# A change to a kernel

A Trainium2 kernel in Tile for eight cores. Each change is traced through the code before it is run; then its result is given, and at the end why.

## The inputs

From the reference program:

~~~python
kernel_name = 'mk_macaron_d1_jaxref_r8_437aff'
~~~

The reference program's inputs, by name, type and shape, before any split over the cores:

~~~text
L0_attn_x: bfloat16 [16, 256, 128]
L0_attn_W_in: bfloat16 [128, 512]
L0_attn_conv_w: bfloat16 [4, 1, 256]
L0_attn_conv_b: bfloat16 [256]
L0_attn_W_x: bfloat16 [256, 96]
L0_attn_W_dt: bfloat16 [64, 256]
L0_attn_b_dt: bfloat16 [256]
L0_attn_A_log: bfloat16 [256, 16]
L0_attn_D: bfloat16 [256]
L0_attn_W_out: bfloat16 [256, 128]
L0_ffn_gate_w: bfloat16 [128, 64]
L0_ffn_gate_b: bfloat16 [64]
L0_ffn_w1: bfloat16 [64, 128, 512]
L0_ffn_b1: bfloat16 [64, 512]
L0_ffn_w2: bfloat16 [64, 512, 128]
L0_ffn_b2: bfloat16 [64, 128]
~~~

## The kernel

This version passes the check below. Parts that the changes do not touch are left out, as marked.

~~~python
from concourse import mybir
import concourse.bass as bass
F32 = mybir.dt.float32
BF = mybir.dt.bfloat16
F16 = mybir.dt.float16
I32 = mybir.dt.int32
U32 = mybir.dt.uint32
A = mybir.AluOpType
AF = mybir.ActivationFunctionType
AX = mybir.AxisListType
RG = [list(range(8))]
LNEXP, GELU = "natural_log_exp_and_others", "gelu_and_others"
R8 = ("core_a", "core_b", "hbm")
def input_shard_spec():
    return {
        "L0_attn_x": (R8, None, None),
        "L0_ffn_w1": (R8, None, None),
        "L0_ffn_b1": (R8, None),
        "L0_ffn_w2": (R8, None, None),
        "L0_ffn_b2": (R8, None),
    }
class K:
    def __init__(self, tc, ins, outs):
        self.tc, self.nc, self.ins, self.outs = tc, tc.nc, ins, outs
    def load(self):
        nc, ins, p = self.nc, self.ins, self.p
        T = lambda shape, dt, name: p.tile(shape, dt, name=name)
# ... lines 28 to 44 left out
        nc.scalar.dma_start(out=self.gw[:], in_=ins["L0_ffn_gate_w"][:, :])
        nc.scalar.dma_start(out=rows[:, 0:64], in_=ins["L0_ffn_gate_b"][:].unsqueeze(0))
        q.dma_start(out=self.b1[:], in_=ins["L0_ffn_b1"][:, :])
        q.dma_start(out=rows[:, 64:1088], in_=ins["L0_attn_conv_w"].rearrange("k o c -> o (k c)"))
        q.dma_start(out=rows[:, 1088:1344], in_=ins["L0_attn_conv_b"][:].unsqueeze(0))
        q.dma_start(out=self.w1[:], in_=ins["L0_ffn_w1"].rearrange("e d h -> d e h"))
        for h in range(2):
            self.load_w2(q, h)
        q.dma_start(out=self.b2[:], in_=ins["L0_ffn_b2"][:, :])
        q.dma_start(out=self.win[:], in_=ins["L0_attn_W_in"][:, :])
    def load_w2(self, q, h):
        q.dma_start(out=self.w2[:, 4 * h:4 * h + 4].rearrange("p e k d -> p e (k d)"),
                    in_=self.ins["L0_ffn_w2"].rearrange("e (p k) d -> p e (k d)", k=4)[:, 4 * h:4 * h + 4])
    def load_rest(self, q):
        ins = self.ins
        q.dma_start(out=self.wx[:], in_=ins["L0_attn_W_x"].rearrange("(m p) c -> p m c", p=128))
        q.dma_start(out=self.wdt[:], in_=ins["L0_attn_W_dt"][:, :])
        q.dma_start(out=self.bdt[:], in_=ins["L0_attn_b_dt"][:].unsqueeze(0))
        q.dma_start(out=self.alog[:], in_=ins["L0_attn_A_log"].rearrange("(m p) n -> p m n", p=128))
        q.dma_start(out=self.dvec[:], in_=ins["L0_attn_D"].rearrange("(m p) -> p m", p=128))
        q.dma_start(out=self.wout[:], in_=ins["L0_attn_W_out"].rearrange("(m p) d -> p m d", p=128))
    def consts(self):
        nc, p = self.nc, self.p
        V, G, S = nc.vector, nc.gpsimd, nc.scalar
        T = lambda shape, dt, name: p.tile(shape, dt, name=name)
        io = lambda t, pat, base=0, cm=0: G.iota(t, pat, base=base, channel_multiplier=cm, allow_small_or_imprecise_dtypes=True)
        S.preload_act_table_set(LNEXP)
        vf = self.vf = T([128, 128], F32, "c_vf")
        io(vf[:], [[1, 128]], 0, -1)
# ... lines 74 to 77 left out
        self.idb = T([128, 128], BF, "idb")
# ... lines 79 to 85 left out
        E = V
# ... lines 87 to 110 left out
        io(self.c64[:], [[0, 8], [1, 64]])
        self.iot = T([128, 512], F16, "iot")
        io(self.iot[:], [[1, 512]])
        self.tokoff = T([128, 8, 4], F32, "tokoff")
        io(self.tokoff[:], [[512, 8], [0, 4]])
# ... lines 116 to 119 left out
        self.shf = T([128, 128], BF, "shf")
        G.tensor_scalar(self.shf[:], df[:], 8.0, None, A.is_equal)
        self.dmx = T([128, 128], BF, "dmx")
        G.tensor_tensor(self.dmx[:], self.idb[:], self.shf[:], A.subtract)
        self.c2 = T([128, 512], BF, "c2")
        G.tensor_tensor(self.c2[:].rearrange("p (e c) -> p e c", e=8), self.c64[:].rearrange("p (e c) -> p e c", e=8),
                        em[:].unsqueeze(2).broadcast_to([128, 8, 64]), A.add)
        self.df, self.dfi = df, dfi
        sk = T([32, 32], F32, "c_sk")
        io(sk[:], [[2, 4], [8, 4], [1, 2]], 0, -1)
        self.s32 = T([32, 32], BF, "s32")
        G.tensor_scalar(self.s32[:], sk[:], 0.0, None, A.is_equal)
        for tb in self.tb[0] + self.tb[1]:
            G.memset(tb[:, :, 134:136], 0.0)
        G.memset(self.g[:], 0.0)
    def consts2(self):
        nc, p = self.nc, self.p
        V, G, S = nc.vector, nc.gpsimd, nc.scalar
        T = lambda shape, dt, name: p.tile(shape, dt, name=name)
        V.tensor_single_scalar(self.dfi[:], self.dfi[:], 7, A.bitwise_and)
        same = T([128, 128], F32, "c_same")
        V.tensor_scalar(same[:], self.dfi[:], 0.0, None, A.is_equal)
        self.mex = T([128, 128], BF, "mex")
        V.scalar_tensor_tensor(self.mex[:], self.df[:], 0.0, same[:], A.is_gt, A.mult)
    def consts_sel(self, a):
        p, S = self.p, self.nc.scalar
        T = lambda shape, dt, name: p.tile(shape, dt, name=name)
        if a == 0:
            self.sel8 = T([8, 512], BF, "sel8")
            S.activation(self.sel8[:].rearrange("p (e c) -> p e c", e=8), self.idb[0:8, 0:8].unsqueeze(2).broadcast_to([8, 8, 64]), AF.Copy)
            self.sel32 = T([32, 4, 512], BF, "sel32")
        for j in (2 * a, 2 * a + 1):
            S.activation(self.sel32[:, j, :].rearrange("p (x c) -> p x c", x=8), self.s32[:, 8 * j:8 * j + 8].unsqueeze(2).broadcast_to([32, 8, 64]), AF.Copy)
    def consts3(self):
        nc, p = self.nc, self.p
        V, G, S = nc.vector, nc.gpsimd, nc.scalar
        T = lambda shape, dt, name: p.tile(shape, dt, name=name)
        V.tensor_scalar(self.dz[:], self.dz[:], self.tf[:, 3:4], None, A.add)
        pid = V.partition_id()
        self.eown = T([128, 8], F32, "eown")
        V.tensor_copy(self.eown[:], self.dz[:, bass.ds(pid * 8, 8)])
    def consts_b1(self):
        nc, P, S = self.nc, self.nc.tensor, self.nc.scalar
        ps = self.psb([128, 32])
        for k in range(4):
            P.transpose(ps[:, 8 * k:8 * k + 8], self.b1[:, k::4], self.idb[0:8, 0:8])
        bt = self.w.tile([128, 32], BF, name="b1t")
        S.activation(bt[:], ps[:], AF.Copy)
        ps = self.psb([32, 128])
        P.transpose(ps[:], bt[:], self.idb[:])
        self.b1k = self.p.tile([32, 128], BF, name="b1k")
        S.activation(self.b1k[:], ps[:], AF.Copy)
    def gate_consts(self):
        nc, p = self.nc, self.p
        V = nc.vector
        T = lambda shape, dt, name: p.tile(shape, dt, name=name)
# ... lines 176 to 185 left out
    def consts_mem(self):
        nc, p = self.nc, self.p
        G = nc.gpsimd
        T = lambda shape, dt, name: p.tile(shape, dt, name=name)
        self.idf = T([128, 128], F32, "idf")
        G.tensor_scalar(self.idf[:], self.vf[:], 0.0, None, A.is_equal)
        self.cm = T([128, 128], BF, "cm")
        G.tensor_scalar(self.cm[:], self.idf[:], -1.0 / 128, None, A.add)
    def consts_mem2(self):
        nc, p = self.nc, self.p
        G = nc.gpsimd
        T = lambda shape, dt, name: p.tile(shape, dt, name=name)
        self.dA = [T([128, 4, 256], BF, f"dA{k}") for k in range(4)]
        for t in self.dA:
            G.memset(t[:, :, 0:1], 0.0)
        self.xpad = [T([128, 259], BF, f"xpad{b}") for b in range(2)]
        for t in self.xpad:
            G.memset(t[:, 0:3], 0.0)
    def consts_mem3(self):
        nc, p = self.nc, self.p
        G = nc.gpsimd
        T = lambda shape, dt, name: p.tile(shape, dt, name=name)
        self.uTz = [T([128, 2, 2, 2, 128], BF, f"uTz{b}") for b in range(2)]
        for t in self.uTz:
            G.memset(t[64:128, 0], 0.0)
            G.memset(t[0:64, 1], 0.0)
    def consts_cw(self):
        nc, S = self.nc, self.nc.scalar
        self.cw = []
        for k in range(2):
            ps = self.ps1()
            nc.tensor.matmul(ps[:], self.one1[:, 0:128], self.rows[:, 64 + 512 * k:576 + 512 * k], start=True, stop=True)
            cw = self.w.tile([128, 512], BF, name=f"cw{k}")
            S.activation(cw[:], ps[:], AF.Copy)
            self.cw.append(cw)
    def consts_wk(self):
        nc, p = self.nc, self.p
        G = nc.gpsimd
        T = lambda shape, dt, name: p.tile(shape, dt, name=name)
        self.wk = T([128, 4, 256], BF, "wk")
        for k in range(2):
            G.tensor_tensor(self.wk[:, 2 * k:2 * k + 2, :], self.win[:, 0:256].unsqueeze(1).broadcast_to([128, 2, 256]),
                            self.cw[k][:].rearrange("p (k c) -> p k c", k=2), A.mult)
    def consts_wk2(self):
        nc, p = self.nc, self.p
        G = nc.gpsimd
        T = lambda shape, dt, name: p.tile(shape, dt, name=name)
        self.wxh = T([128, 2, 96], BF, "wxh")
        G.tensor_scalar(self.wxh[:], self.wx[:], 0.5, None, A.mult)
        self.id64 = T([128, 64], BF, "id64")
        G.tensor_tensor(self.id64[:], self.idb[:, 0:64], self.idb[:, 64:128], A.add)
    def consts_wdt(self):
        nc, p = self.nc, self.p
        P, S = nc.tensor, nc.scalar
        self.wxd = p.tile([128, 2, 256], BF, name="wxd")
        ps = self.psb([64, 2, 128])
        for m in range(2):
            P.transpose(ps[:, m, :], self.wx[:, m, 0:64], self.idb[:])
        self.wxt = self.w.tile([64, 2, 128], BF, name="wxt")
        S.activation(self.wxt[:], ps[:], AF.Copy)
    def consts_wdt2(self):
        P, S = self.nc.tensor, self.nc.scalar
        ps = self.ps1()
        for m in range(2):
            P.matmul(ps[:, 256 * m:256 * m + 256], self.wxt[:, m, :], self.wdt[:], start=True, stop=True)
        S.activation(self.wxd[:].rearrange("p m c -> p (m c)"), ps[:], AF.Copy, scale=0.5)
    def consts_out(self):
        nc, p = self.nc, self.p
        G = nc.gpsimd
        T = lambda shape, dt, name: p.tile(shape, dt, name=name)
        dh = T([128, 2], F32, "dh")
        G.tensor_scalar(dh[:], self.dvec[:], 0.5, None, A.mult)
        self.dd = T([128, 2, 128], BF, "dd")
        for m in range(2):
            G.tensor_scalar(self.dd[:, m], self.idb[:], dh[:, m:m + 1], None, A.mult)
        self.woh = T([128, 2, 128], BF, "woh")
        G.tensor_scalar(self.woh[:], self.wout[:], 0.5, None, A.mult)
    def warm(self, n):
        ps = self.psy()
        for _ in range(n):
            self.nc.tensor.matmul(ps[:], self.onesm[:], self.c64[:], start=True, stop=True)
    def const_A(self):
        S, G = self.nc.scalar, self.nc.gpsimd
        self.Am = self.p.tile([128, 2, 16], F32, name="Am")
        S.activation(self.Am[:], self.alog[:], AF.Exp)
        G.tensor_scalar(self.Am[:], self.Am[:], -1.0, None, A.mult)
    def ps1(self):
        return self.pp.tile([128, 512], F32, name="ps1", tag="ps1", bufs=3)
    def psb(self, shape):
        return self.pp.tile(shape, BF, name="psb", tag="ps1", bufs=3)
    def psy(self):
        return self.pp.tile([128, 512], F32, name="psy", tag="psy", bufs=1)
    def ps2(self):
        return self.pp.tile([128, 1024], F32, name="ps2", tag="ps2", bufs=2)
    def route(self, L, b, xrow, lgmm, cc, then=None):
        nc, w = self.nc, self.w
        V, S, G, P = nc.vector, nc.scalar, nc.gpsimd, nc.tensor
        N = f"{L}{b}"
        bn = w.tile([128, 2, 6], F32, name=f"bn{N}")
        mv = w.tile([128, 2, 2], F32, name=f"mv{N}")
        for i in range(2):
            V.bn_stats(bn[:, i, :], xrow(i))
        for i in range(2):
            V.bn_aggr(mv[:, i, :], bn[:, i, :])
        yield
        rstd = w.tile([128, 2], F32, name=f"rstd{N}")
        S.activation(rstd[:], mv[:, :, 1], AF.Ln, bias=self.eps[:])
        S.activation(rstd[:], rstd[:], AF.Exp, scale=-0.5)
        if then:
            then()
        tb = self.tb[L][b]
        xn = lambda E: [E.tensor_scalar(tb[:, i, 0:128], self.rowsb(L, b, i), mv[:, i, 0:1], rstd[:, i:i + 1], A.subtract, A.mult)
                        for i in range(2)]
        if L == 0:
            xn(G)
        lg = self.ps1()
        for i in range(2):
            lgmm(i, lg[:, 64 * i:64 * i + 64])
        yield
        lo = w.tile([128, 2, 64], F32, name=f"lo{N}")
        m8 = w.tile([128, 2, 8], F32, name=f"m8{N}")
        for i in range(2):
            V.scalar_tensor_tensor(lo[:, i, :], lg[:, 64 * i:64 * i + 64], rstd[:, i:i + 1], self.gb[:], A.mult, A.add)
        for i in range(2):
            V.max(m8[:, i, :], lo[:, i, :])
        mask = w.tile([128, 2, 64], BF, name=f"mask{N}")
        V.tensor_tensor(mask[:], lo[:], m8[:, :, 2:3].broadcast_to([128, 2, 64]), A.is_ge)
        e3 = w.tile([128, 2, 3], F32, name=f"e3{N}")
        V.tensor_tensor(e3[:], m8[:, :, 0:3], m8[:, :, 0:1].broadcast_to([128, 2, 3]), A.subtract)
        ix = w.tile([128, 2, 8], U32, name=f"ix{N}")
        for i in range(2):
            V.max_index(ix[:, i, :], m8[:, i, :], lo[:, i, :])
        cnt = self.cnt[L][b]
        ps = self.ps1()
        P.matmul(ps[0:64, 0:128], mask[:, 0], self.ule[:], start=True, stop=False)
        P.matmul(ps[0:64, 0:128], mask[:, 1], self.ult[:], start=False, stop=True)
        P.matmul(ps[0:64, 128:256], mask[:, 0], self.ule[:], start=True, stop=False)
        P.matmul(ps[0:64, 128:256], mask[:, 1], self.ule[:], start=False, stop=True)
        yield
        S.activation(e3[:], e3[:], AF.Exp)
        S.activation(cnt[:], ps[0:64, 0:256], AF.Copy)
        self.inc[b] = cc.remote_dma_broadcast_einops(self.md[64 * b:64 * b + 64, :], cnt[:], remote_sem=cc.sems[0],
                                                     rearrange="R (S e) t -> S (R e) t", sizes=dict(S=8))
        if L == 1:
            xn(V)
        V.tensor_copy(tb[:, :, 131:134], ix[:, :, 0:3])
        sm = w.tile([128, 2], F32, name=f"sm{N}")
        yield
        V.reduce_sum(sm[:], e3[:], AX.X)
        V.reciprocal(sm[:], sm[:])
        V.scalar_tensor_tensor(tb[:, :, 128:131], e3[:], 0.5, sm[:].unsqueeze(2).broadcast_to([128, 2, 3]), A.mult, A.mult)
        yield
        self.inc[2 + b] = cc.remote_dma_broadcast_einops(
            self.tbl[:].rearrange("(r b p i) f -> b p r (i f)", r=8, b=2, i=2)[b],
            tb[:].rearrange("p i f -> p (i f)"), remote_sem=cc.sems[1], repeat="R p f -> S p R f")
    def experts(self, L, cc, fill=None):
        fill = fill or {}
        run = lambda k: fill[k]() if k in fill else None
        nc, w, tc = self.nc, self.w, self.tc
        V, S, G, P = nc.vector, nc.scalar, nc.gpsimd, nc.tensor
        md, g, tbl, mdx = self.md, self.g, self.tbl, self.mdx
        self.warm(3)
        run("sel0")
        cc.wait_inc(cc.sems[0], self.inc[0] + self.inc[1], acquire=[md[:]])
        px = self.ps1()
        P.matmul(px[:, 0:1], self.mex[:], md[:, 255:256], start=True, stop=True)
        oh = w.tile([128, 512], BF, name="oh")
        pxs = w.tile([128, 1], F32, name="pxs")
        V.tensor_copy(pxs[:], px[:, 0:1])
        V.tensor_scalar(oh[:], self.c2[:], pxs[:], None, A.is_ge)
        run("eown")
        pd = self.ps1()
        P.matmul(pd[:, 0:256], self.dmx[:], md[:], start=True, stop=True)
        P.matmul(pd[:, 256:257], self.shf[:], md[:, 255:256], start=True, stop=True)
        S.activation(mdx[:, 0:257], pd[:, 0:257], AF.Copy)
        run("sel1")
        self.warm(2)
        cl = w.tile([128, 4], F32, name="cl")
        ct = w.tile([128, 4], F32, name="ct")
        tok = w.tile([128, 4], F32, name="tok")
        toki = w.tile([128, 4], U32, name="toki")
        jk = w.tile([128, 256], BF, name="jk")
        jk2 = w.tile([128, 256], BF, name="jk2")
# ... lines 369 to 375 left out
        for q in range(2):
            V.tensor_scalar(cl[:, 2 * q:2 * q + 2], scs[q][:, :, 256], -1.0, self.ccol[:], A.mult, A.add)
        for jj in range(2):
            S.activation(jk2[:], scs[1][:, jj, 0:256], AF.Sign, scale=-1.0, bias=cl[:, 2 + jj:3 + jj], accum_out=ct[:, 2 + jj:3 + jj])
        run("sgn")
        S.preload_act_table_set(GELU)
        for jj in range(2):
            V.tensor_scalar(jk[:], scs[0][:, jj, 0:256], cl[:, jj:jj + 1], None, A.is_le, A.add, accum_out=ct[:, jj:jj + 1])
            V.tensor_tensor(toki[:, jj:jj + 1], ct[:, jj:jj + 1], scs[0][:, jj, 257:258], A.add)
        V.tensor_scalar(ct[:, 2:4], ct[:, 2:4], 0.5, 128.0, A.mult, A.add)
        V.tensor_tensor(toki[:, 2:4], ct[:, 2:4], scs[1][:, :, 257], A.add)
        for q in range(2):
            V.tensor_tensor(tok[:, 2 * q:2 * q + 2], ct[:, 2 * q:2 * q + 2], scs[q][:, :, 257], A.add)
        tks = w.tile([128, 8, 4], F32, name="tks")
        V.tensor_tensor(tks[:], tok[:].unsqueeze(1).broadcast_to([128, 8, 4]), self.tokoff[:], A.subtract)
        tkr, Y = self.tkr[L], self.Y
        cc.wait_inc(cc.sems[1], self.inc[2] + self.inc[3], acquire=[tbl[:]])
        def gather(j):
            G.indirect_dma_start(out=g[:, j, :], out_offset=None, in_=tbl[:, :],
                                 in_offset=bass.IndirectOffsetOnAxis(ap=toki[:, j:j + 1], axis=0),
                                 bounds_check=4095, oob_is_err=False)
        gather(0)
        i0 = cc.remote_dma_broadcast_einops(tkr[:], tks[:], remote_sem=cc.sems[2], rearrange="R p S j -> S p R j")
        for j in range(1, 4):
            gather(j)
        run("wk")
        cc.wait_inc(cc.sems[2], i0, acquire=[tkr[:]])
        gt = w.tile([128, 4], F32, name="gt")
        gm = w.tile([128, 3], F32, name="gm")
        gTs = {}
        def gcopy(j):
            gTs[j] = w.tile([128, 128], BF, name=f"gT{j}")
            V.tensor_copy(gTs[j][:], tp[:, j, :])
            V.scalar_tensor_tensor(gm[:], g[:, j, 131:134], self.eown[:, 2 * j:2 * j + 1], g[:, j, 128:131], A.is_equal, A.mult,
                                   accum_out=gt[:, j:j + 1])
        hps = [self.ps2() for q in range(2)]
        tp = self.psb([128, 4, 128])
        yps = {}
        def bias1(j):
            P.matmul(hps[j // 2][:, 512 * (j % 2):512 * (j % 2) + 512], self.b1k[:], self.sel32[:, j, :], start=True, stop=False)
        def tr(j):
            P.transpose(tp[:, j, :], g[:, j, 0:128], self.idb[:])
        def mm1(j):
            hp = hps[j // 2][:, 512 * (j % 2):512 * (j % 2) + 512]
            gT = gTs[j]
            for k in range(4):
                for e2 in range(2):
                    P.matmul(hp[:, 128 * k + 64 * e2:128 * k + 64 * e2 + 64], self.w1[:, 2 * j + e2, k::4],
                             gT[:, 64 * e2:64 * e2 + 64], start=False, stop=(k == 3 and e2 == 1))
            hT = w.tile([128, 512], BF, name=f"hT{j}")
            S.activation(hT[:], hp, AF.Gelu)
            yp = (self.psy() if j == 2 else self.ps1())[:, 0:128]
            yps[j] = (hT, yp)
        def bias2(j):
            P.matmul(yps[j][1], self.sel8[:, 128 * j:128 * j + 128], self.b2[:], start=True, stop=False)
        def mm2(j):
            hT, yp = yps[j]
            for e2 in range(2):
                for k in range(4):
                    P.matmul(yp[64 * e2:64 * e2 + 64, :], hT[:, 128 * k + 64 * e2:128 * k + 64 * e2 + 64],
                             self.w2[:, 2 * j + e2, k, :], start=False, stop=(k == 3))
            S.activation(self.ysend[L][:, j, :], yp, AF.Copy, scale=gt[:, j:j + 1])
            self.incy = cc.remote_dma_broadcast_einops(Y[j][:], self.ysend[L][:, j, :], remote_sem=cc.sems[3 + j],
                                                       repeat="R p d -> S p R d")
            run(j)
        ohs = iter([(j, r) for j in range(4) for r in range(8)])
        def onehots(n):
            for _ in range(n):
                j, r = next(ohs)
                V.tensor_scalar(self.W[:, j, r, :], self.iot[:], tkr[:, r, j:j + 1], None, A.is_equal)
        for j in range(4):
            bias1(j)
        self.warm(14)
        tr(0)
        onehots(6)
        gcopy(0)
        mm1(0)
        tr(1)
        onehots(4)
        gcopy(1)
        bias2(0)
        mm1(1)
        tr(2)
        onehots(4)
        gcopy(2)
        mm2(0)
        bias2(1)
        mm1(2)
        tr(3)
        onehots(4)
        gcopy(3)
        onehots(14)
        mm2(1)
        bias2(2)
        mm1(3)
        mm2(2)
        bias2(3)
        mm2(3)
    def wait_y(self, cc, q):
        cc.wait_inc(cc.sems[3 + q], self.incy, acquire=[self.Y[q][:]])
    def wt(self, shape, dt, name):
        return self.w.tile(shape, dt, name=name)
    def m_norm(self, b, mid=None):
        V, S, P = self.nc.vector, self.nc.scalar, self.nc.tensor
        pc = self.ps1()
        P.matmul(pc[:, 0:256], self.cm[:], self.x1b[b][:], start=True, stop=True)
        if mid:
            mid(0)
        sq = self.wt([128, 256], BF, f"sq{b}")
        S.activation(sq[:], pc[:, 0:256], AF.Square)
        P.matmul(pc[:, 256:512], self.onesm[:], sq[:], start=True, stop=True)
        if mid:
            mid(1)
        rs = self.wt([128, 256], F32, f"rs{b}")
        S.activation(rs[:], pc[:, 256:512], AF.Ln, bias=self.eps[:])
        S.activation(rs[:], rs[:], AF.Exp, scale=-0.5)
        self.npc, self.nrs = pc, rs
    def m_xp(self, b):
        self.nc.vector.tensor_tensor(self.xpad[b][:, 3:259], self.npc[:, 0:256], self.nrs[:], A.mult)
    def m_cbias(self, b):
        self.pz = []
        for m in range(2):
            pz = self.ps1()
            self.nc.tensor.matmul(pz[:, 0:256], self.rows[:, 1088 + 128 * m:1216 + 128 * m], self.one1[:], start=True, stop=False)
            self.pz.append(pz)
    def m_conv(self, b, m):
        S, P = self.nc.scalar, self.nc.tensor
        xp = self.xpad[b]
        pz = self.pz[m]
        for k in range(4):
            P.matmul(pz[:, 0:256], self.wk[:, k, 128 * m:128 * m + 128], xp[:, k:k + 256], start=False, stop=(k == 3))
        th = self.wt([128, 256], BF, f"th{m}")
        S.activation(th[:], pz[:, 0:256], AF.Tanh, scale=0.5)
        self.nc.vector.scalar_tensor_tensor(self.h2[b][:, m, :], th[:], 1.0, pz[:, 0:256], A.add, A.mult)
    def m_gate(self, b, m):
        S, P = self.nc.scalar, self.nc.tensor
        pz = self.ps1()
        P.matmul(pz[:, 0:256], self.win[:, 256 + 128 * m:384 + 128 * m], self.xpad[b][:, 3:259], start=True, stop=True)
        th = self.wt([128, 256], BF, f"tg{b}{m}")
        S.activation(th[:], pz[:, 0:256], AF.Tanh, scale=0.5)
        self.nc.vector.scalar_tensor_tensor(self.g2[b][:, m, :], th[:], 1.0, pz[:, 0:256], A.add, A.mult)
    def m_proj(self, b):
        nc = self.nc
        V, S, G, P = nc.vector, nc.scalar, nc.gpsimd, nc.tensor
        h2 = self.h2[b]
        self.pd[b] = [None, None]
        def zdt(m):
            z = self.pd[b][m] = self.ps1()[:, 0:256]
            P.matmul(z, self.bdt[:, 128 * m:128 * m + 128], self.one1[:], start=True, stop=False)
            for k in range(2):
                P.matmul(z, self.wxd[:, k, 128 * m:128 * m + 128], h2[:, k, :], start=False, stop=(k == 1))
        zdt(0)
        self.m_sp(b, 0)
        pb = self.ps1()
        for m in range(2):
            P.matmul(pb[0:16, 0:256], self.wxh[:, m, 80:96], h2[:, m, :], start=(m == 0), stop=(m == 1))
        for tt in range(2):
            for m in range(2):
                P.matmul(pb[:, 256 + 16 * tt:272 + 16 * tt], h2[:, m, 128 * tt:128 * tt + 128], self.wxh[:, m, 64:80], start=(m == 0), stop=(m == 1))
        zdt(1)
        C16 = self.wt([16, 256], BF, f"C16{b}")
        S.activation(C16[:], pb[0:16, 0:256], AF.Copy)
        nc.sync.dma_start(out=self.drc[b][:], in_=C16[:])
        for n0 in (0, 4, 8, 12):
            nc.sync.dma_start(out=self.Cb[b][:, n0:n0 + 4, :].rearrange("p n t -> p (n t)"),
                              in_=self.drc[b][n0:n0 + 4, :].rearrange("n t -> (n t)").unsqueeze(0).broadcast_to([128, 1024]))
        Bt = self.wt([128, 2, 16], BF, f"Bt{b}")
        V.tensor_copy(Bt[:].rearrange("p a n -> p (a n)"), pb[:, 256:288])
        self.Bt[b] = Bt
    def m_diag(self, b, gi):
        G = self.nc.gpsimd
        for tt in range(2):
            G.tensor_tensor(self.Dg[b][:, tt, 4 * gi:4 * gi + 4, :], self.id64[:].unsqueeze(1).broadcast_to([128, 4, 64]),
                            self.Bt[b][:, tt, 4 * gi:4 * gi + 4].unsqueeze(2).broadcast_to([128, 4, 64]), A.mult)
    def m_sp(self, b, m):
        S = self.nc.scalar
        z = self.pd[b][m]
        ab = self.ab[m] = self.wt([128, 256], F32, f"ab{m}")
        S.activation(ab[:], z, AF.Abs)
        S.activation(ab[:], ab[:], AF.Exp, scale=-1.0)
        S.activation(ab[:], ab[:], AF.Ln, bias=1.0)
    def m_dt(self, b, m):
        nc = self.nc
        V, P = nc.vector, nc.tensor
        dt = self.dt[b][:, m, :]
        V.scalar_tensor_tensor(dt, self.pd[b][m], 0.0, self.ab[m][:], A.max, A.add)
        u = self.wt([128, 256], BF, f"u{m}")
        V.scalar_tensor_tensor(u[:], dt, 0.5, self.h2[b][:, m, :], A.mult, A.mult)
        pu = self.pu = self.psb([128, 2, 128])
        for tt in range(2):
            P.transpose(pu[:, tt, :], u[:, 128 * tt:128 * tt + 128], self.idb[:])
    def m_uz(self, b, m, e0, e1):
        V, S = self.nc.vector, self.nc.scalar
        uz, pu = self.uTz[b], self.pu
        for h, e in ((0, e0), (1, e1)):
            o, i = uz[64 * h:64 * h + 64, h, m], pu[64 * h:64 * h + 64]
            if e is V:
                V.tensor_copy(o, i)
            else:
                S.activation(o, i, AF.Copy)
    def m_exps(self, g):
        S = self.nc.scalar
        b, m, gi = g // 8, g // 4 % 2, g % 4
        for n in range(4):
            S.activation(self.dA[g % 4][:, n, 1:256], self.dt[b][:, m, 1:256], AF.Exp, scale=self.Am[:, m, 4 * gi + n:4 * gi + n + 1])
    def m_dbu(self, g):
        P = self.nc.tensor
        b, m, gi = g // 8, g // 4 % 2, g % 4
        pq = self.ps2()
        pq4 = pq[:].rearrange("p (n t) -> p n t", n=4)
        for n2 in range(2):
            for tt in range(2):
                for gg in range(2):
                    c0 = 128 * tt + 64 * gg
                    P.matmul(pq4[:, 2 * n2:2 * n2 + 2, c0:c0 + 64], self.uTz[b][:, gg, m, tt, :],
                             self.Dg[b][:, tt, 4 * gi + 2 * n2:4 * gi + 2 * n2 + 2, :], start=True, stop=True)
        self.pq[g] = pq
    def m_scan(self, g, eng=None):
        V, G = self.nc.vector, self.nc.gpsimd
        st = self.w.tile([128, 4, 256], BF, name="st", tag="st", bufs=3)
        V.tensor_tensor_scan(st[:].rearrange("p n t -> p (n t)"), self.dA[g % 4][:].rearrange("p n t -> p (n t)"), self.pq.pop(g)[:], 0.0, A.mult, A.add)
        self.st[g] = st
        self.m_cmul(g, eng or G)
    def m_cmul(self, g, eng):
        b, gi = g // 8, g % 4
        pr = self.w.tile([128, 4, 256], BF, name="pr", tag="pr", bufs=3)
        eng.tensor_tensor(pr[:], self.st.pop(g)[:], self.Cb[b][:, 4 * gi:4 * gi + 4, :], A.mult)
        self.pr[g] = pr
    def m_sum(self, g):
        V, P = self.nc.vector, self.nc.tensor
        b, m, gi = g // 8, g // 4 % 2, g % 4
        if gi == 0:
            self.py = self.psy()
        pr = self.pr.pop(g)
        for n in range(4):
            P.matmul(self.py[:, 0:256], self.idb[:], pr[:, n, :], start=(gi == 0 and n == 0), stop=(gi == 3 and n == 3))
            if gi == 2 and n == 3:
                P.matmul(self.py[:, 0:256], self.dd[:, m, :], self.h2[b][:, m, :], start=False, stop=False)
    def m_yg(self, b, m):
        self.nc.vector.tensor_tensor(self.yg[b][:, m, :], self.py[:, 0:256], self.g2[b][:, m, :], A.mult)
    def m_out(self, b, cc):
        nc = self.nc
        V, S, G, P = nc.vector, nc.scalar, nc.gpsimd, nc.tensor
# ... lines 619 to 633 left out
        def copies():
            for i in range(2):
                S.activation(self.x2r[b][:, i, :], prs[i][:, 0:128], AF.Copy)
        def lgmm(i, out):
            P.matmul(out, x2T[:, i:256:2], self.gwc[:], start=True, stop=True)
        yield from self.route(1, b, lambda i: prs[i][:, 0:128], lgmm, cc, copies)
    def rowsb(self, L, b, i):
        return self.xr[:, 2 * b + i, :] if L == 0 else self.x2r[b][:, i, :]
    def run(self):
        tc, nc = self.tc, self.nc
        ET = mybir.EngineType
        with tc.sbuf_pool(name="sb", bufs=1) as self.p, tc.sbuf_pool(name="wk", bufs=1) as self.w, \
                tc.psum_pool(name="pp", bufs=1) as self.pp, \
                tc.tile_pool(name="dr", bufs=1, space=bass.MemoryType.DRAM) as self.dr, \
                tc.manual_schedule(engines={ET.PE, ET.Activation, ET.DVE, ET.Pool}):
            self.body()
    def body(self):
        tc, nc, p, dr = self.tc, self.nc, self.p, self.dr
        V, S, G, P = nc.vector, nc.scalar, nc.gpsimd, nc.tensor
        T = lambda shape, dt, name: p.tile(shape, dt, name=name)
        two = lambda shape, dt, name: [T(shape, dt, f"{name}{b}") for b in range(2)]
        self.tbl = dr.tile([4096, 136], BF, name="tbl")
        self.drc = [dr.tile([16, 256], BF, name=f"drc{b}") for b in range(2)]
# ... lines 657 to 659 left out
        self.tb = [two([128, 2, 136], BF, f"tb{L}") for L in (0, 1)]
        self.tkr = [T([128, 8, 4], F32, f"tkr{L}") for L in (0, 1)]
        self.ysend = [T([128, 4, 128], BF, f"ys{L}") for L in (0, 1)]
        self.Y = [T([128, 8, 128], BF, f"Y{j}") for j in range(4)]
        self.W = T([128, 4, 8, 512], BF, "W")
# ... lines 665 to 669 left out
        self.h2 = two([128, 2, 256], BF, "h2")
# ... lines 671 to 675 left out
        self.Bt, self.pq, self.pr, self.inc, self.ab, self.st, self.pd = {}, {}, {}, {}, {}, {}, {}
# ... lines 677 to 680 left out
        with tc.collective(replica_groups=RG, shared_outs=shared + [self.tkr[0][:]], sems=7) as cc:
            self.consts()
            self.warm(4)
            tp = self.psb([128, 4, 128])
            for t in range(4):
                P.transpose(tp[:, t, :], self.xr[:, t, :], self.idb[:])
            def lgmm(b):
                def f(i, out):
                    for k in range(2):
                        P.matmul(out, xT[b][:, i:256:2], self.gwh[:, k], start=(k == 0), stop=(k == 1))
                return f
            rt = [self.route(0, b, lambda i, b=b: self.xr[:, 2 * b + i, :], lgmm(b), cc) for b in range(2)]
            xv = lambda b: xT[b][:].rearrange("p (t i) -> p i t", i=2)
            next(rt[0])
            S.activation(xv(0), tp[:, 0:2], AF.Copy)
            self.gate_consts()
            next(rt[0])
            next(rt[1])
            S.activation(xv(1), tp[:, 2:4], AF.Copy)
            next(rt[1])
            self.consts_b1()
            self.warm(2)
            next(rt[0])
            next(rt[1])
            next(rt[0])
            next(rt[1])
            next(rt[0])
            next(rt[0], None)
            next(rt[1])
            next(rt[1], None)
            self.consts2()
            def sgn():
                self.consts_sel(1)
                self.load_rest(nc.scalar)
            def f0():
                self.consts_mem()
            def f2():
                self.consts_mem2()
                self.consts_wdt()
            def f3():
                self.consts_mem3()
                self.consts_wdt2()
            self.experts(0, cc, {"eown": self.consts3, "sel0": self.consts_cw, "sel1": lambda: self.consts_sel(0), "sgn": sgn,
                                 "wk": self.consts_wk, 0: f0, 1: self.consts_wk2, 2: f2, 3: f3})
            po = [self.ps2() for b in range(2)]
            def comb(b, j):
                if j == 0:
                    P.matmul(po[b][:, 0:256], self.idb[:], xT[b][:], start=True, stop=False)
                for r in range(8):
                    P.matmul(po[b][:, 0:256], self.Y[j][:, r, :], self.W[:, j, r, 256 * b:256 * b + 256],
                             start=False, stop=(j == 3 and r == 7))
            S.preload_act_table_set(LNEXP)
            for j in range(3):
                self.wait_y(cc, j)
                comb(0, j)
            self.wait_y(cc, 3)
            comb(0, 3)
            V.tensor_copy(self.x1b[0][:], po[0][:, 0:256])
            self.m_norm(0)
            self.m_cbias(0)
            comb(1, 0)
            self.m_xp(0)
            S.preload_act_table_set(GELU)
            self.m_conv(0, 0)
            self.m_conv(0, 1)
            comb(1, 1)
            S.preload_act_table_set(LNEXP)
            self.m_proj(0)
            self.const_A()
            comb(1, 2)
            for gi in range(4):
                self.m_diag(0, gi)
            self.m_dt(0, 0)
            self.m_uz(0, 0, V, V)
            self.m_exps(0)
            self.m_dbu(0)
            S.activation(self.x1T[0][:], po[0][:, 0:256], AF.Copy)
            self.m_sp(0, 1)
            self.m_exps(1)
            self.m_dbu(1)
            comb(1, 3)
            S.activation(self.x1b[1][:], po[1][:, 0:256], AF.Copy)
            S.activation(self.x1T[1][:], po[1][:, 0:256], AF.Copy)
        self.m_scan(0)
        self.m_dt(0, 1)
# ... lines 766 to 769 left out
        self.m_uz(0, 1, V, V)
        self.m_exps(3)
        self.m_dbu(2)
        S.preload_act_table_set(GELU)
        self.m_scan(2)
        self.consts_out()
        self.m_dbu(3)
# ... lines 777 to 783 left out
        for m in range(2):
            self.m_gate(1, m)
        S.preload_act_table_set(LNEXP)
        self.m_dbu(4)
        self.m_exps(4)
# ... lines 789 to 817 left out
        with tc.collective(replica_groups=RG, shared_outs=shared + [self.tkr[1][:]] + [a[:] for a in allo], sems=10) as cc:
# ... lines 819 to 845 left out
            big = [self.ps2() for b in range(2)]
            def comb(t, j):
                b, i = divmod(t, 2)
                for r in range(8):
                    P.matmul(big[b][:, 512 * i:512 * i + 128], self.W[:, j, r, 256 * b + i:256 * b + 256:2], self.Y[j][:, r, :],
                             start=(j == 0 and r == 0), stop=(j == 3 and r == 7))
            for j in range(3):
                self.wait_y(cc, j)
            for t in range(2):
                for j in range(3):
                    comb(t, j)
            self.wait_y(cc, 3)
            pieces = [(0, (0, 1)), (1, (2,)), (2, (3,))]
            incs = []
# ... lines 860 to 869 left out
            for q, ts in pieces:
                cc.wait_inc(cc.sems[7 + q], incs[q], acquire=[allo[q][:]])
                b, i = divmod(ts[0], 2)
                for h in range(2):
# ... lines 874 to 879 left out
def kernel(tc, ins, outs):
    K(tc, ins, outs).run()
~~~

## The check

Each version is built for the chip and then run in the instruction-level simulator with its race detector on. The run must end, and the outputs must be finite and agree with the reference within bounds. A version can fail by a data race, a semaphore race, a deadlock, NaN or inf, wrong values, a read of memory that it has not written, or a refusal by the build. The simulator fills memory that was never written with NaN and refuses most reads of bytes that still belong to an earlier tile. Tile gives a tile its slot at its first write; tiles of one tag take their slots in the order in which the code first writes them, while other ready work may be reordered; a deadlock over slots is found when the kernel is built.

## Change 1, to the kernel above

~~~diff
--- before.py
+++ after.py
@@ -9,7 +9,7 @@
 AF = mybir.ActivationFunctionType
 AX = mybir.AxisListType
 RG = [list(range(8))]
-LNEXP, GELU = "natural_log_exp_and_others", "gelu_and_others"
+LNEXP, GELU, EXPT = "natural_log_exp_and_others", "gelu_and_others", "exp_and_others"
 R8 = ("core_a", "core_b", "hbm")
 def input_shard_spec():
     return {
@@ -48,8 +48,7 @@
         q.dma_start(out=rows[:, 64:1088], in_=ins["L0_attn_conv_w"].rearrange("k o c -> o (k c)"))
         q.dma_start(out=rows[:, 1088:1344], in_=ins["L0_attn_conv_b"][:].unsqueeze(0))
         q.dma_start(out=self.w1[:], in_=ins["L0_ffn_w1"].rearrange("e d h -> d e h"))
-        for h in range(2):
-            self.load_w2(q, h)
+        self.load_w2(q, 0)
         q.dma_start(out=self.b2[:], in_=ins["L0_ffn_b2"][:, :])
         q.dma_start(out=self.win[:], in_=ins["L0_attn_W_in"][:, :])
     def load_w2(self, q, h):
@@ -131,7 +130,6 @@
         G.tensor_scalar(self.s32[:], sk[:], 0.0, None, A.is_equal)
         for tb in self.tb[0] + self.tb[1]:
             G.memset(tb[:, :, 134:136], 0.0)
-        G.memset(self.g[:], 0.0)
     def consts2(self):
         nc, p = self.nc, self.p
         V, G, S = nc.vector, nc.gpsimd, nc.scalar
@@ -141,14 +139,15 @@
         V.tensor_scalar(same[:], self.dfi[:], 0.0, None, A.is_equal)
         self.mex = T([128, 128], BF, "mex")
         V.scalar_tensor_tensor(self.mex[:], self.df[:], 0.0, same[:], A.is_gt, A.mult)
-    def consts_sel(self, a):
+    def consts_sel8(self):
+        self.sel8 = self.p.tile([8, 512], BF, name="sel8")
+        self.nc.scalar.activation(self.sel8[:].rearrange("p (e c) -> p e c", e=8),
+                                  self.idb[0:8, 0:8].unsqueeze(2).broadcast_to([8, 8, 64]), AF.Copy)
+    def consts_sel(self, js):
         p, S = self.p, self.nc.scalar
-        T = lambda shape, dt, name: p.tile(shape, dt, name=name)
-        if a == 0:
-            self.sel8 = T([8, 512], BF, "sel8")
-            S.activation(self.sel8[:].rearrange("p (e c) -> p e c", e=8), self.idb[0:8, 0:8].unsqueeze(2).broadcast_to([8, 8, 64]), AF.Copy)
-            self.sel32 = T([32, 4, 512], BF, "sel32")
-        for j in (2 * a, 2 * a + 1):
+        if js[0] == 0:
+            self.sel32 = p.tile([32, 4, 512], BF, name="sel32")
+        for j in js:
             S.activation(self.sel32[:, j, :].rearrange("p (x c) -> p x c", x=8), self.s32[:, 8 * j:8 * j + 8].unsqueeze(2).broadcast_to([32, 8, 64]), AF.Copy)
     def consts3(self):
         nc, p = self.nc, self.p
@@ -218,12 +217,13 @@
             cw = self.w.tile([128, 512], BF, name=f"cw{k}")
             S.activation(cw[:], ps[:], AF.Copy)
             self.cw.append(cw)
-    def consts_wk(self):
+    def consts_wk(self, ks):
         nc, p = self.nc, self.p
         G = nc.gpsimd
         T = lambda shape, dt, name: p.tile(shape, dt, name=name)
-        self.wk = T([128, 4, 256], BF, "wk")
-        for k in range(2):
+        if ks[0] == 0:
+            self.wk = T([128, 4, 256], BF, "wk")
+        for k in ks:
             G.tensor_tensor(self.wk[:, 2 * k:2 * k + 2, :], self.win[:, 0:256].unsqueeze(1).broadcast_to([128, 2, 256]),
                             self.cw[k][:].rearrange("p (k c) -> p k c", k=2), A.mult)
     def consts_wk2(self):
@@ -294,13 +294,14 @@
         if then:
             then()
         tb = self.tb[L][b]
-        xn = lambda E: [E.tensor_scalar(tb[:, i, 0:128], self.rowsb(L, b, i), mv[:, i, 0:1], rstd[:, i:i + 1], A.subtract, A.mult)
-                        for i in range(2)]
-        if L == 0:
-            xn(G)
+        xn = lambda E, i: E.tensor_scalar(tb[:, i, 0:128], self.rowsb(L, b, i), mv[:, i, 0:1], rstd[:, i:i + 1], A.subtract, A.mult)
+        if L == 0 and b == 0:
+            xn(G, 0)
+            xn(G, 1)
         lg = self.ps1()
         for i in range(2):
             lgmm(i, lg[:, 64 * i:64 * i + 64])
+        self.xn1 = [lambda: xn(G, 0), lambda: xn(G, 1)]
         yield
         lo = w.tile([128, 2, 64], F32, name=f"lo{N}")
         m8 = w.tile([128, 2, 8], F32, name=f"m8{N}")
@@ -310,11 +311,6 @@
             V.max(m8[:, i, :], lo[:, i, :])
         mask = w.tile([128, 2, 64], BF, name=f"mask{N}")
         V.tensor_tensor(mask[:], lo[:], m8[:, :, 2:3].broadcast_to([128, 2, 64]), A.is_ge)
-        e3 = w.tile([128, 2, 3], F32, name=f"e3{N}")
-        V.tensor_tensor(e3[:], m8[:, :, 0:3], m8[:, :, 0:1].broadcast_to([128, 2, 3]), A.subtract)
-        ix = w.tile([128, 2, 8], U32, name=f"ix{N}")
-        for i in range(2):
-            V.max_index(ix[:, i, :], m8[:, i, :], lo[:, i, :])
         cnt = self.cnt[L][b]
         ps = self.ps1()
         P.matmul(ps[0:64, 0:128], mask[:, 0], self.ule[:], start=True, stop=False)
@@ -322,12 +318,22 @@
         P.matmul(ps[0:64, 128:256], mask[:, 0], self.ule[:], start=True, stop=False)
         P.matmul(ps[0:64, 128:256], mask[:, 1], self.ule[:], start=False, stop=True)
         yield
-        S.activation(e3[:], e3[:], AF.Exp)
         S.activation(cnt[:], ps[0:64, 0:256], AF.Copy)
         self.inc[b] = cc.remote_dma_broadcast_einops(self.md[64 * b:64 * b + 64, :], cnt[:], remote_sem=cc.sems[0],
                                                      rearrange="R (S e) t -> S (R e) t", sizes=dict(S=8))
+        e3 = w.tile([128, 2, 3], F32, name=f"e3{N}")
+        V.tensor_tensor(e3[:], m8[:, :, 0:3], m8[:, :, 0:1].broadcast_to([128, 2, 3]), A.subtract)
+        S.activation(e3[:], e3[:], AF.Exp)
+        ix = w.tile([128, 2, 8], U32, name=f"ix{N}")
+        for i in range(2):
+            V.max_index(ix[:, i, :], m8[:, i, :], lo[:, i, :])
         if L == 1:
-            xn(V)
+            xn(V, 0)
+            xn(V, 1)
+        elif b == 0:
+            self.xn1[0]()
+        else:
+            self.xn1[1]()
         V.tensor_copy(tb[:, :, 131:134], ix[:, :, 0:3])
         sm = w.tile([128, 2], F32, name=f"sm{N}")
         yield
@@ -345,7 +351,6 @@
         V, S, G, P = nc.vector, nc.scalar, nc.gpsimd, nc.tensor
         md, g, tbl, mdx = self.md, self.g, self.tbl, self.mdx
         self.warm(3)
-        run("sel0")
         cc.wait_inc(cc.sems[0], self.inc[0] + self.inc[1], acquire=[md[:]])
         px = self.ps1()
         P.matmul(px[:, 0:1], self.mex[:], md[:, 255:256], start=True, stop=True)
@@ -359,7 +364,7 @@
         P.matmul(pd[:, 256:257], self.shf[:], md[:, 255:256], start=True, stop=True)
         S.activation(mdx[:, 0:257], pd[:, 0:257], AF.Copy)
         run("sel1")
-        self.warm(2)
+        self.warm(1)
         cl = w.tile([128, 4], F32, name="cl")
         ct = w.tile([128, 4], F32, name="ct")
         tok = w.tile([128, 4], F32, name="tok")
@@ -378,7 +383,8 @@
         for jj in range(2):
             S.activation(jk2[:], scs[1][:, jj, 0:256], AF.Sign, scale=-1.0, bias=cl[:, 2 + jj:3 + jj], accum_out=ct[:, 2 + jj:3 + jj])
         run("sgn")
-        S.preload_act_table_set(GELU)
+        if L == 1:
+            S.preload_act_table_set(GELU)
         for jj in range(2):
             V.tensor_scalar(jk[:], scs[0][:, jj, 0:256], cl[:, jj:jj + 1], None, A.is_le, A.add, accum_out=ct[:, jj:jj + 1])
             V.tensor_tensor(toki[:, jj:jj + 1], ct[:, jj:jj + 1], scs[0][:, jj, 257:258], A.add)
@@ -389,6 +395,7 @@
         tks = w.tile([128, 8, 4], F32, name="tks")
         V.tensor_tensor(tks[:], tok[:].unsqueeze(1).broadcast_to([128, 8, 4]), self.tokoff[:], A.subtract)
         tkr, Y = self.tkr[L], self.Y
+        self.tkrL = tkr
         cc.wait_inc(cc.sems[1], self.inc[2] + self.inc[3], acquire=[tbl[:]])
         def gather(j):
             G.indirect_dma_start(out=g[:, j, :], out_offset=None, in_=tbl[:, :],
@@ -398,7 +405,7 @@
         i0 = cc.remote_dma_broadcast_einops(tkr[:], tks[:], remote_sem=cc.sems[2], rearrange="R p S j -> S p R j")
         for j in range(1, 4):
             gather(j)
-        run("wk")
+        run("wk0")
         cc.wait_inc(cc.sems[2], i0, acquire=[tkr[:]])
         gt = w.tile([128, 4], F32, name="gt")
         gm = w.tile([128, 3], F32, name="gm")
@@ -438,39 +445,46 @@
             self.incy = cc.remote_dma_broadcast_einops(Y[j][:], self.ysend[L][:, j, :], remote_sem=cc.sems[3 + j],
                                                        repeat="R p d -> S p R d")
             run(j)
-        ohs = iter([(j, r) for j in range(4) for r in range(8)])
-        def onehots(n):
-            for _ in range(n):
-                j, r = next(ohs)
-                V.tensor_scalar(self.W[:, j, r, :], self.iot[:], tkr[:, r, j:j + 1], None, A.is_equal)
+        if L == 0:
+            onehots = self.onehots(0, 256)
+        else:
+            onehots = self.onehots(0, 512)
+        n0, n1 = ((4, 3), (6, 4))[L]
+        self.warm(5)
         for j in range(4):
             bias1(j)
-        self.warm(14)
+        self.warm(8)
         tr(0)
-        onehots(6)
+        onehots(n0)
         gcopy(0)
         mm1(0)
         tr(1)
-        onehots(4)
+        onehots(n1)
         gcopy(1)
         bias2(0)
         mm1(1)
         tr(2)
-        onehots(4)
+        onehots(n1)
         gcopy(2)
         mm2(0)
         bias2(1)
         mm1(2)
         tr(3)
-        onehots(4)
+        onehots(n1)
         gcopy(3)
-        onehots(14)
+        onehots(32)
         mm2(1)
         bias2(2)
         mm1(3)
         mm2(2)
         bias2(3)
         mm2(3)
+    def onehots(self, t0, t1):
+        it = iter([(j, r) for j in range(4) for r in range(8)])
+        def f(n):
+            for j, r in [x for _, x in zip(range(n), it)]:
+                self.nc.vector.tensor_scalar(self.W[:, j, r, t0:t1], self.iot[:, t0:t1], self.tkrL[:, r, j:j + 1], None, A.is_equal)
+        return f
     def wait_y(self, cc, q):
         cc.wait_inc(cc.sems[3 + q], self.incy, acquire=[self.Y[q][:]])
     def wt(self, shape, dt, name):
@@ -527,11 +541,15 @@
         zdt(0)
         self.m_sp(b, 0)
         pb = self.ps1()
-        for m in range(2):
-            P.matmul(pb[0:16, 0:256], self.wxh[:, m, 80:96], h2[:, m, :], start=(m == 0), stop=(m == 1))
         for tt in range(2):
             for m in range(2):
                 P.matmul(pb[:, 256 + 16 * tt:272 + 16 * tt], h2[:, m, 128 * tt:128 * tt + 128], self.wxh[:, m, 64:80], start=(m == 0), stop=(m == 1))
+        Bt = self.wt([128, 2, 16], BF, f"Bt{b}")
+        V.tensor_copy(Bt[:].rearrange("p a n -> p (a n)"), pb[:, 256:288])
+        self.Bt[b] = Bt
+        pb = self.ps1()
+        for m in range(2):
+            P.matmul(pb[0:16, 0:256], self.wxh[:, m, 80:96], h2[:, m, :], start=(m == 0), stop=(m == 1))
         zdt(1)
         C16 = self.wt([16, 256], BF, f"C16{b}")
         S.activation(C16[:], pb[0:16, 0:256], AF.Copy)
@@ -539,9 +557,6 @@
         for n0 in (0, 4, 8, 12):
             nc.sync.dma_start(out=self.Cb[b][:, n0:n0 + 4, :].rearrange("p n t -> p (n t)"),
                               in_=self.drc[b][n0:n0 + 4, :].rearrange("n t -> (n t)").unsqueeze(0).broadcast_to([128, 1024]))
-        Bt = self.wt([128, 2, 16], BF, f"Bt{b}")
-        V.tensor_copy(Bt[:].rearrange("p a n -> p (a n)"), pb[:, 256:288])
-        self.Bt[b] = Bt
     def m_diag(self, b, gi):
         G = self.nc.gpsimd
         for tt in range(2):
@@ -699,29 +714,34 @@
             S.activation(xv(1), tp[:, 2:4], AF.Copy)
             next(rt[1])
             self.consts_b1()
-            self.warm(2)
+            self.consts_sel((0,))
             next(rt[0])
             next(rt[1])
+            self.consts2()
             next(rt[0])
+            self.consts_sel((1,))
             next(rt[1])
+            self.load_w2(nc.scalar, 1)
+            S.preload_act_table_set(GELU)
             next(rt[0])
             next(rt[0], None)
             next(rt[1])
             next(rt[1], None)
-            self.consts2()
+            G.memset(self.g[:], 0.0)
             def sgn():
-                self.consts_sel(1)
                 self.load_rest(nc.scalar)
-            def f0():
+                self.consts_sel8()
+                self.consts_cw()
+            def f1():
                 self.consts_mem()
-            def f2():
+                self.consts_wk2()
+            def f3():
+                self.consts_wdt2()
                 self.consts_mem2()
-                self.consts_wdt()
-            def f3():
                 self.consts_mem3()
-                self.consts_wdt2()
-            self.experts(0, cc, {"eown": self.consts3, "sel0": self.consts_cw, "sel1": lambda: self.consts_sel(0), "sgn": sgn,
-                                 "wk": self.consts_wk, 0: f0, 1: self.consts_wk2, 2: f2, 3: f3})
+            self.experts(0, cc, {"eown": self.consts3, "sel1": lambda: self.consts_sel((2, 3)), "sgn": sgn,
+                                 "wk0": lambda: self.consts_wk((0,)), 0: lambda: self.consts_wk((1,)), 1: f1,
+                                 2: self.consts_wdt, 3: f3})
             po = [self.ps2() for b in range(2)]
             def comb(b, j):
                 if j == 0:
@@ -730,30 +750,35 @@
                     P.matmul(po[b][:, 0:256], self.Y[j][:, r, :], self.W[:, j, r, 256 * b:256 * b + 256],
                              start=False, stop=(j == 3 and r == 7))
             S.preload_act_table_set(LNEXP)
-            for j in range(3):
+            self.const_A()
+            onehots = self.onehots(256, 512)
+            for j in range(4):
                 self.wait_y(cc, j)
                 comb(0, j)
-            self.wait_y(cc, 3)
-            comb(0, 3)
             V.tensor_copy(self.x1b[0][:], po[0][:, 0:256])
+            onehots(8)
             self.m_norm(0)
             self.m_cbias(0)
             comb(1, 0)
             self.m_xp(0)
-            S.preload_act_table_set(GELU)
+            onehots(4)
+            S.preload_act_table_set(EXPT)
             self.m_conv(0, 0)
+            onehots(2)
             self.m_conv(0, 1)
+            onehots(4)
             comb(1, 1)
             S.preload_act_table_set(LNEXP)
             self.m_proj(0)
-            self.const_A()
-            comb(1, 2)
+            onehots(2)
             for gi in range(4):
                 self.m_diag(0, gi)
             self.m_dt(0, 0)
             self.m_uz(0, 0, V, V)
+            onehots(12)
             self.m_exps(0)
             self.m_dbu(0)
+            comb(1, 2)
             S.activation(self.x1T[0][:], po[0][:, 0:256], AF.Copy)
             self.m_sp(0, 1)
             self.m_exps(1)
@@ -770,7 +795,7 @@
         self.m_uz(0, 1, V, V)
         self.m_exps(3)
         self.m_dbu(2)
-        S.preload_act_table_set(GELU)
+        S.preload_act_table_set(EXPT)
         self.m_scan(2)
         self.consts_out()
         self.m_dbu(3)
~~~

### Trace

1. The diff in order.
- `EXPT` names a third activation table set.
- `load` keeps only `load_w2(q, 0)`; half 1 moves to the body on `nc.scalar`.
- The memset of `self.g` leaves `consts` for the body.
- `consts_sel` is split into `consts_sel8` and `consts_sel(js)`. `consts_wk` takes `ks`.
- `route`: normalised rows of `b == 1` are deferred through `self.xn1`; `e3` and `ix` move behind the `cnt` broadcast.
- `experts`: `run("sel0")` is gone, warm counts change, GELU is preloaded there only for L 1, and one-hots come from `self.onehots(t0, t1)`.
- `m_proj`: `pb` becomes two `ps1` tiles and `Bt` comes earlier.
- `body`: fills are re-dealt, `const_A` moves, the second half of `W` is built between the combines, `comb(1, 2)` goes behind `m_dbu(0)`, and two GELU preloads become EXPT.

2. `self.xn1` is one attribute shared by two generators: which closure runs?
The second stage of `rt[0]` sets it, then the second stage of `rt[1]` overwrites it. Both fourth stages come later. So `rt[0]` calls `xn1[0]`, which writes `tb[0][1][:, 0, 0:128]`, and `rt[1]` calls `xn1[1]`, which writes `tb[0][1][:, 1, 0:128]`. Each closure holds the `mv`, `rstd` and `tb` of `b = 1`; `mv` and `rstd` are written in that generator's earlier stages. `tb[0][0]` is filled directly by `xn(G, 0)` and `xn(G, 1)`. Columns 128:131, 131:134 and 134:136 still have their writers. The `tb` broadcast of `rt[1]` is traced after all of them. For L 1 the branch `if L == 1` calls its own `xn(V, …)`. No row is missing.

3. Moved `e3` and `ix`: is anything read early?
`e3` is written by the subtract, then Exp, then read by `V.reduce_sum` after the next yield. `ix` is written before `V.tensor_copy(tb[:, :, 131:134], …)`. `m8` and `lo` are SBUF tiles that stay alive. Closed.

4. Table sets. The GELU preload stands after the fourth stage of `rt[1]`, so both `e3` Exp calls are ahead of it. The fifth stages hold no ACT arithmetic. Up to Gelu the printed ACT work is Copy and Sign, and the Trainium skill's activation page says that cheap functions are filler in every set and lists sign in its cheapest precision class. It also says that a compiler pass puts a load before any activation that needs one, so a missing member costs a reload. Under EXPT the printed work is Tanh, Copy and Exp; that page lists exp and tanh in `exp_and_others`. `const_A` runs its Exp just after the LNEXP preload.

5. Selector tiles. `consts_sel((0,))` allocates `sel32` and writes j = 0; `(1,)` follows between the routes; `(2, 3)` runs at "sel1". `bias1(j)` reads all four later. `sel8` is written in `sgn`, ahead of `bias2(0)`. `s32` and `idb` come from `consts`.

6. `cw` and `wk`. `sgn` runs `consts_cw`, which writes `cw[0]` and `cw[1]`. "wk0" allocates `wk` and fills k 0:2 from `cw[0]`; `run(0)` fills 2:4. `m_conv` reads them later.
Does the move press on `ps1`, with three slots? Earlier users are `px`, freed by the `pxs` copy, and `pd`, freed by the `mdx` copy; both readers precede. `scs[q]` is indexed to column 257 in two halves; its allocation is left out. At fp32 two such halves exceed one bank, so it does not fit a `ps1` tile. The ACT copies of the two `cw` tiles wait on their matmuls and stand behind earlier ACT work that does not need `tp`, so `tp` then finds a slot.

7. Other fills. `cm` and `wxh` come in `f1`; `wxt` at 2; `wxd`, `dA`, `xpad` and `uTz` in `f3`. Their readers (`m_norm`, `m_proj`, `m_scan`, `m_conv`, `m_gate`, `m_dbu`) follow `experts`. On PE, `consts_wdt` sits between `mm2(2)` and `bias2(3)`: `tp` is finished by `gcopy(3)`, and `yp0` and `yp1` by their scaled copies, all traced earlier.

8. `g` and `w2`. `G.memset(self.g[:], 0.0)` is traced after the routes and before `gather(0)`, so Tile orders the DMA write behind it. `w2[:, 4:8]` is first read in `mm2(2)`, since 2·2 = 4; its DMA is traced before `experts`.

9. One-hots by count. `zip(range(n), it)` tests the range first, so a finished call drops no pair.
L 0 in `experts`: 4 + 3 + 3 + 3 = 13, then `onehots(32)` takes the last 19. Columns 0:256 are complete before `comb(0, 0)`.
L 1: 6 + 4·3 = 18, then 14, over 0:512.
Body, columns 256:512: 8, 12, 14, 18, 20, 32. `comb(1, 0)` needs 8 and has 8; `comb(1, 1)` needs 16 and has 18; `comb(1, 2)` needs 24 and has 32; `comb(1, 3)` needs 32 and has 32. A read of unwritten `W` is ruled out by `onehots(12)` before `comb(1, 2)`. `self.tkrL` is still `tkr[0]` there, inside the first collective, already acquired by the wait on `cc.sems[2]`.

10. `ps2`, two slots: can the new PE order lock up?
`po[0]` and `po[1]` hold both. `m_dbu(0)` needs the slot of `po[0]`, whose last reader is the `x1T[0]` copy, traced later on ACT. ACT reaches it after `m_exps(0)`, which needs `dt` and `Am`. `dt` needs `m_dt(0, 0)` on DVE, ahead of which stand only one-hots, `Bt` and earlier work. None of these needs `comb(1, 2)`, now behind `m_dbu(0)` on PE.
`m_dbu(1)` needs a slot while `po[1]` stays open until `comb(1, 3)`. It gets the slot of `pq[0]` after `m_scan(0)` on DVE; that scan needs `m_dbu(0)` and `dA[0]`, and no printed DVE work ahead of it needs `comb(1, 3)`, because both `po[1]` copies are on ACT. No cycle.

11. `ps1` in `m_proj(0)`. `pc` is freed by `m_xp`, the two `pz` by the `m_conv` products. `z0` takes one slot and stays until `m_dt(0, 0)`. The first `pb` is freed by the `Bt` copy, the second by the `C16` copy; `z1` needs the third slot. At most `z0`, second `pb` and `z1` are live together. `Bt` on DVE stands behind only `m_conv` and one-hots, so PE cannot wait for it in a circle. `pu` then takes the slot `C16` frees. The call for `b = 1` is left out; the peak stays three there, as the first `pb` is freed by its own adjacent copy.

12. Written-bits in the new `pb` tiles. Each 16-column group runs start then stop before the next begins, so a clear of the bank's bits meets only finished groups. Reads are `pb[:, 256:288]` of the first tile and `pb[0:16, 0:256]` of the second, exactly the written areas.

13. `consts2` now runs between the routes: `dfi` and `df` exist from `consts`, and `mex` is ready before `px`. The one-hot slices of fp16 `iot` are SBUF operands on VectorE, with an fp32 `[128, 1]` scalar. No tile grows.

14. Weighing. No fault was found. The riskiest new access is PE reading `W[:, j, r, 256:512]` in `comb(1, 2)`, closed by `onehots(12)`; next is `m_dbu(0)` ahead of `comb(1, 2)`, closed by the ACT copy of `x1T[0]`. What remains open is in the left-out middle section. The forecast is a pass.

Verdict before the run: it passes the check (chance of passing: 85 in 100).

### Result

The version passed the check.

## Why change 1 passed

A near version read memory that it had not written, or went out of bounds:

~~~text
concourse.bass_interp.WorkerFailure: Worker process crashed during simulation: 1 (exit code 1), 2 (exit code 1), 3 (exit code 1), 4 (exit code 1), 5 (exit code 1), 6 (exit code 1), 7 (exit code 1), 8 (exit code 1)
Worker 1 raised RuntimeError: Attempt to read data for sbuf tensor W_128 (id: 24) accessed memory that's uninitialized
(The other workers' errors are in this exception's `raised`, and on stderr.)
~~~

From that version to this one:

~~~diff
--- before.py
+++ after.py
@@ -772,5 +772,4 @@
             self.m_proj(0)
             onehots(2)
-            comb(1, 2)
             for gi in range(4):
                 self.m_diag(0, gi)
@@ -780,4 +779,5 @@
             self.m_exps(0)
             self.m_dbu(0)
+            comb(1, 2)
             S.activation(self.x1T[0][:], po[0][:, 0:256], AF.Copy)
             self.m_sp(0, 1)
~~~

The weak place is `comb(1, 2)`, which reads `self.W[:, 2, r, 256:512]` for r = 0 to 7. Pairs are written in order j, r, so these are pairs 17 to 24 counted from 1.

The one-hot calls give running totals of 8, 12, 14, 18, 20 and 32. This version places `comb(1, 2)` after `onehots(12)`, `m_exps(0)` and `m_dbu(0)`, when all 32 pairs have been written. `comb(1, 0)` and `comb(1, 1)` need 8 and 16 pairs and have 8 and 18.

The near version places `comb(1, 2)` straight after `onehots(2)`, at 20 pairs. For r = 4 to 7 the matmul comes in the code before the write, so no dependency makes it wait. Its run stopped with `Attempt to read data for sbuf tensor W_128 (id: 24) accessed memory that's uninitialized`. The message names `W` but not the slice; those four r are the slice, since no other line differs and every other read of `W` in the printed code has its writes ahead of it.

The deciding rule, which the failed run bears out: Tile by itself orders a read behind a write only if the write precedes it in the code, and the simulator refuses a matmul's read of bytes never written.

On a chip. No chip run of this version is shown, and a pass in the simulator leaves that open.

The trace in hindsight. Step 9 decided the case. Its recount, 8, 12, 14, 18, 20, 32 against needs of 8, 16, 24, 32, holds, and it names `onehots(12)`, the line whose position the near version shows to matter.

Step 11 says that `Bt` "stands behind only `m_conv` and one-hots". The printed DVE queue also holds `m_xp` and the `x1b[0]` copy ahead of it; both precede `m_proj`, so its conclusion stands.

Step 4 says that under EXPT "the printed work is Tanh, Copy and Exp". Between each EXPT preload and the next LNEXP preload the printed ACT work is Tanh alone, from `m_conv` and `m_gate`; Copy or Exp could stand there only in left-out lines. Step 7 counts `wxt` among the tiles whose readers follow `experts`, but `consts_wdt2` reads it inside `experts`, at fill 3, after its write at fill 2. Neither slip changes the forecast.

Step 6 rests on the left-out allocation of `scs`, and step 11's remark on `b = 1` on left-out calls. The pass settles, for the simulator, the doubts over slots in steps 10 and 11 and over the left-out middle section in step 14.

To carry over. When writes of one tile are spread in batches between its readers, keep a running count of slices written and compare it with the slices each reader needs at its place in the code; moving the reader across one batch can decide the case.
